# A change to a kernel

A Trainium2 kernel in raw Bass. Each change is traced through the code before it is run; then its result is given, and at the end why.

## The inputs

From the reference program:

~~~python
kernel_name = 'mk_recurrent_d2_jaxref_r4_91b905'
~~~

The reference program's inputs, by name, type and shape:

~~~text
L0_attn_x: float32 [4, 2048, 256]
L0_attn_w_qkv: float32 [768, 256]
L0_attn_w_out: float32 [256, 256]
L0_attn_b_out: float32 [256]
L0_ffn_gate_w: float32 [16, 256]
L0_ffn_We1: float32 [16, 127, 256]
L0_ffn_be1: float32 [16, 127]
L0_ffn_We3: float32 [16, 127, 256]
L0_ffn_be3: float32 [16, 127]
L0_ffn_We2: float32 [16, 255, 128]
L0_ffn_be2: float32 [16, 255]
L0_ffn_Ws1: float32 [255, 256]
L0_ffn_bs1: float32 [255]
L0_ffn_Ws3: float32 [255, 256]
L0_ffn_bs3: float32 [255]
L0_ffn_Ws2: float32 [255, 256]
L0_ffn_bs2: float32 [255]
L1_attn_W_q: float32 [256, 256]
L1_attn_W_k: float32 [256, 256]
L1_attn_W_v: float32 [256, 256]
L1_attn_W_o: float32 [256, 256]
L1_attn_gn_weight: float32 [256]
L1_attn_gn_bias: float32 [256]
L1_ffn_w_gate: float32 [704, 256]
L1_ffn_w_up: float32 [704, 256]
L1_ffn_w_down: float32 [256, 704]
~~~

## The kernel

This version passes the check below. Parts that the changes do not touch are left out, as marked.

~~~python
from contextlib import ExitStack
import math
import numpy as np
import concourse.bass as bass
from concourse import mybir
ALU = mybir.AluOpType
ACT = mybir.ActivationFunctionType
AX = mybir.AxisListType.X
F32, F16, BF16, I32 = mybir.dt.float32, mybir.dt.float16, mybir.dt.bfloat16, mybir.dt.int32
P = 128
D = 256
C = D // P
BATCH, SEQ = 4, 2048
TOK = BATCH * SEQ
TILES = TOK // P
TB = SEQ // P
G = 4
GROUPS = TILES // G
H, DH = 16, 16
E, TOPK = 16, 2
INTER = 127
# ... lines 22 to 34 left out
Y_SCALE, ST_SCALE = 2.0 ** -4, 2.0 ** -8
WS = 64.0
EPS_LN, EPS_T, EPS_DEN, EPS_GN = 1e-5, 1e-6, 1e-6, 1e-5
LAG = 2
EXPERT_TILES = 2
# ... lines 40 to 67 left out
    def __init__(self, n, slot, pair, slot4=None):
        self.n, self.slot, self.pair, self.slot4 = n, slot, pair, slot4
def done4(t):
    return t.n + 5
def done(t):
    return t.n + (LAG + 1)
def prev(t):
    return t.n + LAG
def free(t):
    return t.n + 1
# ... lines 78 to 112 left out
class Phase(ExitStack):
# ... lines 114 to 121 left out
    def sb(self, name, shape, dt=F32):
        return self.enter_context(self.nc.sbuf_tensor(f"{self.name}_{name}", shape, dt))
# ... lines 124 to 126 left out
    def sems(self, names):
        return [self.sem(n) for n in names.split()]
    def slot_sems(self, name):
        return [self.sem(f"{name}{u}") for u in range(LAG)]
def prime(eng, *sems):
    for s in sems:
        eng.sem_inc(s, LAG)
def through(eng, passed):
    eng.sem_inc(passed, 1)
def split3(pe, out, lhs, rhs, first, last):
    pairs = ((0, 0), (1, 0), (0, 1))
    for n, (a, b) in enumerate(pairs):
        mm = pe.matmul(out, lhs[a], rhs[b], start=first and n == 0, stop=last and n == 2,
                       skip_group_check=True)
    return mm
class SplitWeights:
    def __init__(self, ph, loads, jobs, stages=None):
# ... lines 144 to 146 left out
        self.const, self.hi, self.lo = ph.sems("wconst whi wlo")
# ... lines 148 to 154 left out
    def act_split(self, act):
        for stage, ready, (_, hi, _) in zip(self.stages, self.landed_at, self.jobs):
            act.wait_ge(ready, 16)
            act.activation(hi, stage[:], ACT.Copy, scale=WS).then_inc(self.hi, 1)
    def dve_split(self, dve):
        for n, (stage, (_, hi, lo)) in enumerate(zip(self.stages, self.jobs)):
            dve.wait_ge(self.hi, n + 1)
            dve.scalar_tensor_tensor(lo, stage[:], WS, hi, ALU.mult, ALU.subtract).then_inc(self.lo, 1)
# ... lines 163 to 170 left out
class Quant:
    MAGIC = 2.0 ** 22
    LEAST = 1.5 * 2.0 ** 22
    def __init__(self, ph, name, width, scale, work=None, rstep=None):
        self.width, self.blocks, self.scale_out = width, width // BLK, scale
        sb = lambda n, w, dt=F32: ph.sb(f"{name}_{n}", [P, LAG, w], dt)
# ... lines 177 to 186 left out
        (self.am, self.st, self.rs, self.v, self.mg, self.up, self.q, self.xq, self.hi, self.lo, self.filled) = (
            ph.sem(f"{name}_{n}") for n in "amax step rstep v magic up q xq hi lo filled".split())
# ... lines 189 to 220 left out
    def act_magic(self, act, t):
# ... lines 222 to 224 left out
        act.activation(self.big[:, u], self.work[u], ACT.Abs, scale=self.MAGIC).then_inc(self.mg, 1)
    def dve_round(self, dve, t):
        u = t.slot
        dve.wait_ge(self.mg, done(t))
        dve.scalar_tensor_tensor(self.work[u], self.big[:, u], self.LEAST, self.work[u],
                                 ALU.max, ALU.subtract).then_inc(self.up, 1)
    def dve_grid(self, dve, t):
        u = t.slot
        dve.wait_ge(self.up, done(t))
        dve.scalar_tensor_tensor(self.work[u], self.big[:, u], self.LEAST, self.work[u],
                                 ALU.max, ALU.subtract).then_inc(self.q, 1)
# ... lines 236 to 242 left out
    def act_hi(self, act, t, out):
        act.wait_ge(self.xq, done(t))
        act.activation(out, self.shaped(t, out), ACT.Copy, scale=self.scale_out).then_inc(self.hi, 1)
    def low(self, eng, t, hi, lo):
        eng.wait_ge(self.hi, done(t))
        if self.scale_out == 1:
            eng.tensor_tensor(lo, self.shaped(t, hi), hi, ALU.subtract).then_inc(self.lo, 1)
        else:
            eng.scalar_tensor_tensor(lo, self.shaped(t, hi), self.scale_out, hi, ALU.mult, ALU.subtract).then_inc(self.lo, 1)
# ... lines 252 to 262 left out
class QuantApart(QuantLeast):
# ... lines 264 to 272 left out
    def act_magic(self, act, t):
# ... lines 274 to 276 left out
        act.activation(self.big[:, u], self.work[u], ACT.Abs, scale=self.MAGIC).then_inc(self.mg, 1)
    def dve_grid(self, dve, t):
        u = t.slot
        dve.wait_ge(self.up, done(t))
        dve.scalar_tensor_tensor(self.big[:, u], self.big[:, u], self.LEAST, self.work[u],
                                 ALU.max, ALU.subtract).then_inc(self.q, 1)
# ... lines 283 to 289 left out
class WeightRounding:
# ... lines 291 to 294 left out
    def __init__(self, ph, ps, w_dram, ident, GU, DN):
# ... lines 296 to 302 left out
        self.s_turn, self.s_evac = ph.sems("wturn wevac")
        self.bank = ps[:, 7, :].bitcast(F16)
# ... lines 305 to 311 left out
        both = 2 * FF // P
# ... lines 313 to 361 left out
    def act_evacuate(self, act, n):
# ... lines 363 to 367 left out
        act.activation(dst, src, ACT.Copy).then_inc(self.s_evac, 1)
def phase_norm_ffn(nc, ps, x_dram, mhalf, xT_all, xq_T, GU, DN, W1, apart, loads, jobs):
    half, both, K, U = FF // 2, 2 * FF // P, 11, 2
    PAIRS = TILES // U
    with Phase(nc, "ffn") as ph:
# ... lines 373 to 380 left out
        th = ph.sb("th", [P, LAG, 2, half])
# ... lines 382 to 398 left out
        s_sum, s_sq, s_ve, s_rstd, s_shift, s_xn, s_hi, s_lo, s_pass = ph.sems(
            "sum sq ve rstd shift xn hi lo pass")
        s_up, s_th, s_h = ([ph.sem(f"{n}{k}") for k in range(2)] for n in ("up", "th", "h"))
        s_upc, s_down, s_g, s_const, s_whi, s_wlo, s_least, s_away = ph.sems("upc down g const whi wlo least away")
# ... lines 403 to 436 left out
        def _(pe):
# ... lines 438 to 455 left out
            def down(t):
                pe.wait_ge(s_hT[t.slot], landed(t))
                pe.wait_ge(s_g, prev(t))
                for c in range(both + FFC):
                    ins = pe.matmul(down_ps, hT[:, t.slot, c % both], DN[:, c], start=c == 0,
                                    stop=c == both + FFC - 1, skip_group_check=True)
# ... lines 462 to 464 left out
        def _(act):
            prime(act, s_sum, s_sq, s_xn, s_hi, *s_th, s_upc, s_g)
            fq.prime_act(act)
            nq.prime_act(act)
            def row_sums(p):
# ... lines 470 to 472 left out
                for k in range(U):
                    ins = act.activation(junk[:, k], xin[:, p.slot, k], ACT.Copy, accum_out=sums[:, p.slot, k:k + 1])
                ins.then_inc(s_sum, 1)
            def row_squares(p):
# ... lines 477 to 479 left out
                for k in range(U):
                    ins = act.activation(junk[:, k], xin[:, p.slot, k], ACT.Square, bias=away[:, p.slot, k:k + 1],
                                         accum_out=squares[:, p.slot, k:k + 1])
                ins.then_inc(s_sq, 1)
            def normalise(p):
# ... lines 485 to 487 left out
                for k in range(U):
                    ins = act.activation(xn[:, p.slot, k], xin[:, p.slot, k], ACT.Identity,
                                         scale=rstd[:, p.slot, k:k + 1], bias=shift[:, p.slot, k:k + 1])
                ins.then_inc(s_xn, 1)
            def upper(p):
                act.wait_ge(s_xn, done(p))
                act.wait_ge(s_turn[p.slot], slot_free(p))
                act.activation(x16[:, p.slot, :, 0:D], xn[:, p.slot], ACT.Copy).then_inc(s_hi, 1)
# ... lines 496 to 498 left out
            def sigmoid(k):
                def stage(t):
                    act.wait_ge(s_up[k], done(t))
                    act.wait_ge(s_h[k], free(t))
                    act.activation(th[:, t.slot, k], gate[k], ACT.Silu, scale=1 / WS).then_inc(s_th[k], 1)
                return stage
            def up_copy(t):
                act.wait_ge(s_up[0], done(t))
                act.activation(up0[:, t.slot], upp[0], ACT.Copy, scale=1 / WS).then_inc(s_upc, 1)
# ... lines 508 to 510 left out
            def output(t):
                act.wait_ge(s_down, done(t))
                out = as_float32(xq_T)[:, bass.ds(t.n, 1)].rearrange("p o d -> p (o d)")
                act.activation(out, down_ps, ACT.Silu, scale=1 / WS).then_inc(s_g, 1)
            def weights_hi(t):
                for n, job in enumerate(jobs):
                    if isinstance(t.n, int) and t.n == TILES - 9 + 6 * n:
                        act.wait_ge(s_stage[n], 16)
                        act.activation(job[1], stage, ACT.Copy, scale=WS).then_inc(s_whi, 1)
# ... lines 520 to 524 left out
        def _(dve):
            prime(dve, s_h[1])
# ... lines 527 to 533 left out
            def swish(t):
# ... lines 535 to 537 left out
                dve.scalar_tensor_tensor(h[:, u, half:FF], th[:, u, 1], 1 / WS, upp[1],
# ... lines 539 to 543 left out
            def weights_lo(t):
                for n, job in enumerate(jobs):
                    if isinstance(t.n, int) and t.n == TILES - 9 + 6 * n:
                        dve.wait_ge(s_whi, n + 1)
                        dve.scalar_tensor_tensor(job[2], stage, WS, job[1], ALU.mult, ALU.subtract).then_inc(s_wlo, 1)
# ... lines 549 to 564 left out
        def _(pool):
            prime(pool, s_ve, s_away, s_rstd, s_shift, s_lo, s_h[0])
            fq.prime_low(pool)
            nq.prime_low(pool)
            def mean(p):
                pool.wait_ge(s_sum, done(p))
                pool.wait_ge(s_sq, free(p))
                through(pool, s_pass)
                pool.tensor_scalar(away[:, p.slot], sums[:, p.slot], -1 / D, None, ALU.mult).then_inc(s_away, 1)
            def rsqrt(p):
                pool.wait_ge(s_sq, done(p))
                through(pool, s_pass)
# ... lines 577 to 583 left out
            def part_lo(p):
                pool.wait_ge(s_hi, done(p))
                pool.tensor_tensor(x16[:, p.slot, :, D:2 * D], xn[:, p.slot], x16[:, p.slot, :, 0:D],
                                   ALU.subtract).then_inc(s_lo, 1)
            def quantised_lo(p):
                nq.low(pool, p, q16[:, p.slot, :, 0:D], q16[:, p.slot, :, D:2 * D])
            def swish(t):
# ... lines 591 to 594 left out
                pool.tensor_tensor(h[:, u, 0:half], th[:, u, 0], up0[:, u], ALU.mult).then_inc(s_h[0], 1)
# ... lines 596 to 602 left out
def phase_front(nc, ps, x_dram, ident, mhalf, mhalf8, xT_all, x16_dram, gate, scores, loads, jobs, consts, w_lo, w_hi,
# ... lines 604 to 606 left out
    with Phase(nc, "front") as ph:
# ... lines 608 to 624 left out
        cnt, pad, pinc, offset = (ph.sb(n, [P, E]) for n in ("cnt", "pad", "pinc", "offset"))
        cmp, te = ph.sb("cmp", [P, EXPERT_TILES, E]), ph.sb("te", [P, EXPERT_TILES])
# ... lines 627 to 630 left out
        (s_fill, s_stats, s_mv, s_ve, s_rstd, s_shift, s_xn, s_hi, s_lo, s_tr, s_eva, s_evd, s_gate, s_m, s_z, s_exp,
         s_sum, s_rsum, s_sc) = ph.sems("fill stats mv ve rstd shift xn hi lo tr eva evd gate m z exp sum rsum sc")
        (s_step, s_hit, s_cnt, s_last, s_choice, s_share, s_beyond, s_zero, s_bout, s_bin, s_digits,
         s_word) = ph.sems("step hit cnt last choice share beyond zero bout bin digits word")
# ... lines 635 to 675 left out
        def _(pool):
            for dst, value in ((mhalf[:, 0:G], -0.5), (mhalf8[:], -0.5), (mhalf[:, G:2 * G], 0.5)):
                pool.memset(dst, value).then_inc(s_fill, 1)
            pool.wait_ge(s_fill, 3)
# ... lines 680 to 688 left out
            def part_lo(t):
                pool.wait_ge(s_hi, t.n + 1)
                pool.tensor_tensor(x16[:, t.n % 4, :, D:2 * D], xn[:, t.slot], x16[:, t.n % 4, :, 0:D],
                                   ALU.subtract).then_inc(s_lo, 1)
# ... lines 693 to 699 left out
            pool.tensor_tensor(m1[:], m1[:], w1[:], ALU.subtract).then_inc(s_share, 1)
            pool.tensor_tensor(m2[:], m2[:], w2[:], ALU.subtract).then_inc(s_share, 1)
# ... lines 702 to 711 left out
        def _(act):
            def evacuate(t):
                act.wait_ge(s_tr, t.n + 1)
                act.activation(half(t, 0), trans[t.n % 3][0], ACT.Copy).then_inc(s_eva, 1)
            def exponent(t):
                act.wait_ge(s_z, t.n + 1)
                if t.n >= LAG:
                    act.wait_ge(s_sc, t.n - 1)
                act.activation(pexp[:, t.slot], z[:, t.slot], ACT.Exp, scale=1 / WS).then_inc(s_exp, 1)
            def normalise(t):
# ... lines 722 to 724 left out
                for k in range(G):
                    ins = act.activation(xn[:, t.slot, k], xin[:, t.n % 4, k], ACT.Identity,
                                         scale=rstd[:, t.slot, k:k + 1], bias=shift[:, t.slot, k:k + 1])
                ins.then_inc(s_xn, 1)
            def part_hi(t):
# ... lines 730 to 733 left out
                act.activation(x16[:, t.n % 4, :, 0:D], xn[:, t.slot], ACT.Copy).then_inc(s_hi, 1)
# ... lines 735 to 739 left out
        def _(pe):
# ... lines 741 to 752 left out
            def route(t):
# ... lines 754 to 757 left out
                if t.n >= LAG:
                    pe.wait_ge(s_z, t.n - 1)
                for k in range(G):
                    for c in range(C):
                        xk = xT_all[:, t.n * G + k]
                        ins = split3(pe, logits[t.slot][:, k], (xk[:, c], xk[:, C + c]),
# ... lines 764 to 777 left out
        def _(dve):
# ... lines 779 to 802 left out
            def largest(t):
# ... lines 804 to 809 left out
                dve.tensor_tensor(z[:, u], logits[u], m[:, u].unsqueeze(2).to_broadcast([P, G, E]),
                                  ALU.subtract).then_inc(s_z, 1)
# ... lines 812 to 866 left out
            step(dve.tensor_tensor(cnt[:], ends, starts, ALU.subtract))
# ... lines 868 to 878 left out
            step(dve.tensor_reduce(te[:], cmp[:], AX, ALU.add))
            step(dve.tensor_scalar(te[:], te[:], float(E - 1), None, ALU.min))
            dve.scalar_tensor_tensor(digits[:, 0:1], te[:, 1:2], float(E), te[:, 0:1], ALU.mult, ALU.add).then_inc(s_digits, 1)
            step(dve.tensor_tensor(offset[:], pinc[:], pad[:], ALU.subtract))
            step(dve.tensor_tensor(offset[:], offset[:], starts, ALU.subtract))
            dve.wait_ge(s_cnt, 2)
            step(dve.tensor_tensor(pos[:], rank, count[:, 1:].rearrange("p (e n) -> p e n", n=TILES), ALU.add))
            step(dve.tensor_tensor(pos[:], pos[:], offset[:].unsqueeze(2).to_broadcast([P, E, TILES]), ALU.add))
            step(dve.tensor_tensor(cand[:], pos[:], hit16[:], ALU.mult))
            folded(ALU.max, cand, rest, b, every)
            step(dve.tensor_copy(pos_hi[:], b[:]))
            dve.wait_ge(s_share, 6)
            folded(ALU.add, cand, pos, a, every)
            step(dve.tensor_tensor(pos_lo[:], a[:], b[:], ALU.subtract))
            dve.wait_ge(s_word, 1)
            dve.tensor_copy(tile_expert[:], words)
def phase_dense(nc, ps, xT_all, w0, bias, ones2, half, kv_sum, pos_lo, pos_hi, x16_dram, slots_dram, z_dram, e_dram, E16, late, s_zeroed):
# ... lines 896 to 902 stand in the diff
        u1 = ph.sb("u1", [P, LAG, SINTER])
        rows = late[:, LAG * 2 * D * 2 + 4 * 2 * D:LAG * 2 * D * 2 + 4 * 2 * D + 4 * 2 * D * 2].bitcast(F32).rearrange(
            "p (u k d) -> p u k d", u=4, k=2)
        hs = [rows[:, u, 0] for u in range(4)]
        zs = [rows[:, (u + ZLAG) % 4, 1] for u in range(4)]
        hs16 = ph.sb("hs16", [P, 4, 2, D], F16)
        hT = ph.sb("hT", [P, 4, 2 * C, P], F16)
        x16 = late[:, LAG * 2 * D * 2:LAG * 2 * D * 2 + 4 * 2 * D].rearrange("p (u k) -> p u k", u=4)
        junk = late[:, 0:LAG * 2 * D * 2].bitcast(F32).rearrange("p (u k d) -> p u k d", u=LAG, k=2)
        sums2, se = ph.sb("sums2", [P, LAG, 2]), ph.sb("se", [P, LAG, 2])
# ... lines 913 to 920 stand in the diff
        s_ehi, s_elo = ph.sems("ehi elo")
        s_eload = [ph.sem(f"eload{u}") for u in range(4)]
        def quarter(k):
            return slice(k * EQ, min((k + 1) * EQ, EW))
        kvp = [ps[:, u, :] for u in range(LAG)]
        shp = [ps[:, 2 + u, :] for u in range(LAG)]
        sums = [ps[:, 4 + u, 0:C * (P + 2)].rearrange("p (c m) -> p c m", c=C) for u in range(2)]
        zp = [ps[:, 6 + u, 0:s2] for u in range(LAG)]
        block = ph.enter_context(nc.Block())
        @block.sync
        def _(sp):
# ... lines 932 to 935 left out
            def turn(t):
                sp.wait_ge(s_hlo, done(t))
                if t.n >= 4:
                    sp.wait_ge(s_z, t.n - 4 + LAG + 1)
                sp.dma_start_transpose(hT[:, t.n % 4], hs16[:, t.n % 4].rearrange("p k d -> p (k d)")
                                       ).then_inc(s_hT[t.n % 4], 16)
            def store(t):
                sp.wait_ge(s_zc, done(t))
                sp.wait_ge(s_time, t.n + ZLAG + LAG + 1)
                sp.dma_start(token_tiles(z_dram)[t.n], zs[t.n % 4]).then_inc(s_store[t.n % 4], 16)
            def expert_load(t):
                if t.n >= 4:
                    sp.wait_ge(s_elo, t.n - 3)
                at = quarter(t.n % 4)
                sp.dma_start(e_stage[:, t.n % 4, 0:at.stop - at.start], e_dram[t.n // 4][:, at]).then_inc(s_eload[t.n % 4], 16)
            unrolled(TILES, [(7, turn), (0, rows_in), (11, expert_load), (12, store)])
            for u in range(4):
                sp.wait_ge(s_store[u], 16 * (TILES // 4))
# ... lines 954 to 973 stand in the diff
                batch, first = t.n // TB, t.n % TB == 0
                if first and batch >= 2:
                    pe.wait_ge(s_kvadd, batch - 1)
                for c in range(C):
                    keys = [k16[:, t.slot, part, c * P:(c + 1) * P] for part in range(2)]
                    vals = [v16[:, t.slot, part, c, 0:P + 1] for part in range(2)]
                    for n, (x, y) in enumerate(((0, 0), (1, 0), (0, 1))):
                        ins = pe.matmul(sums[batch % 2][:, c, 0:P + 1], keys[x], vals[y], start=c == 0 and n == 0 and first,
                                        stop=n == 2, skip_group_check=True)
                ins.then_inc(s_kvs, 1)
            def down(t):
                pe.wait_ge(s_hT[t.slot4], 16 * (t.n // 4) + 16)
                pe.wait_ge(s_zc, free(t))
                pe.wait_ge(s_zsq, free(t))
                for c in range(C):
                    split3(pe, zp[t.slot], (hT[:, t.slot4, c], hT[:, t.slot4, C + c]),
                           (w0("s2", c, 0), w0("s2", c, 1)), c == 0, False)
                pe.matmul(zp[t.slot], ones2[:], bias("s2"), start=False, stop=True,
                          skip_group_check=True).then_inc(s_z, 1)
            unrolled(TILES, [(7, down), (3, kv_product), (0, project)], 4)
        @block.scalar
# ... lines 995 to 1000 stand in the diff
                act.wait_ge(s_kvs, free(t))
                act.activation(v16[:, u, 0, :, 0:P], kvp[u][:, D:2 * D].rearrange("p (c m) -> p c m", c=C),
                               ACT.Copy, scale=1 / WS).then_inc(s_vhi, 1)
                act.wait_ge(s_kp, free(t))
                act.activation(kr[:, u], kvp[u][:, 0:D], ACT.Relu, scale=-1 / WS).then_inc(s_kr, 1)
                act.wait_ge(s_sh, done(t))
# ... lines 1007 to 1017 stand in the diff
                act.activation(junk[:, t.slot, 0, 0:SINTER], hs[t.slot4][:, 1:D], ACT.Square,
                               accum_out=ss[t.slot]).then_inc(s_sq, 1)
            def hidden_hi(t):
                act.wait_ge(s_time, done(t))
                act.wait_ge(s_hT[t.slot4], 16 * (t.n // 4))
                act.activation(hs16[:, t.slot4, 0], hs[t.slot4], ACT.Copy).then_inc(s_hhi, 1)
            def z_out(t):
                act.wait_ge(s_z, done(t))
                act.wait_ge(s_store[t.slot4], 16 * (t.n // 4))
                act.activation(zs[t.slot4][:, 1:D], zp[t.slot], ACT.Copy, scale=1 / WS).then_inc(s_zc, 1)
                act.wait_ge(s_time, t.n + ZLAG + 1)
                act.wait_ge(s_zsq, free(t))
                act.activation(junk[:, t.slot, 1, 0:OUTW], zp[t.slot], ACT.Square, scale=1 / WS,
                               accum_out=ssz[t.slot]).then_inc(s_zsq, 1)
            def expert_hi(t):
                at = quarter(t.slot4)
                act.wait_ge(s_eload[t.slot4], 16 * (t.n // 4) + 16)
                part = E16[:, bass.ds(t.n // 4, 1), 0, at].rearrange("p o k -> p (o k)")
                act.activation(part, e_stage[:, t.slot4, 0:at.stop - at.start], ACT.Copy, scale=WS).then_inc(s_ehi, 1)
# ... lines 1037 to 1052 stand in the diff
                if not isinstance(t.n, int) or t.n >= 4:
                    dve.wait_ge(s_hhi, t.n - 4 + LAG + 1)
# ... lines 1055 to 1066 stand in the diff
            def add_sums(t):
                if t.n % TB == TB - 1:
                    dve.wait_ge(s_kvs, done(t))
                    dve.tensor_copy(kv_sum[:, t.n // TB, :, 0:P + 1], sums[t.n // TB % 2][:, :, 0:P + 1]).then_inc(s_kvadd, 1)
            def expert_lo(t):
                at = quarter(t.n % 4)
                dve.wait_ge(s_ehi, t.n + 1)
                hi, lo = (E16[:, t.n // 4, k, at] for k in range(2))
                dve.scalar_tensor_tensor(lo, e_stage[:, t.n % 4, 0:at.stop - at.start], WS, hi, ALU.mult,
                                         ALU.subtract).then_inc(s_elo, 1)
            unrolled(TILES, [(4, add_sums), (3, hidden_lo), (2, key_lo), (1, elementwise), (11, expert_lo)], 4)
        @block.gpsimd
        def _(pool):
            prime(pool, s_te, s_time)
            pool.memset(sums2[:], 0.0).then_inc(s_zfill, 1)
            pool.wait_ge(s_zfill, 1)
            def times(n):
                u, z = n % LAG, n - ZLAG
                pool.wait_ge(s_te, n + 1)
                if n < TILES:
                    pool.wait_ge(s_sq, n + LAG + 1)
                    if n >= 4:
                        pool.wait_ge(s_hlo, n - 4 + LAG + 1)
                if z >= 0:
                    pool.wait_ge(s_zsq, z + LAG + 1)
                    pool.wait_ge(s_store[z % 4], 16 * (z // 4))
                through(pool, s_pass)
                pool.tensor_scalar(se[:, u], sums2[:, u], 1.0, EPS_T, ALU.add, ALU.max).then_inc(s_te, 1)
                pool.wait_ge(s_te, n + LAG + 1)
                first = 0 if n < TILES else 1
                pool.tensor_tensor(rows[:, n % 4, first:2, 0], se[:, u, first:2], half[:, first:2], ALU.pow).then_inc(s_time, 1)
            def scatter(t):
                pool.wait_ge(s_x16[t.n % 4], 16 * (t.n // 4) + 16)
                through(pool, s_pass)
# ... lines 1101 to 1111 left out
def phase_experts(nc, ps, E16, B16, ones2, power, tile_expert, slots_dram, rows_dram, late, kv_sum, kvm16, blocks, heads):
# ... lines 1113 to 1115 left out
    with Phase(nc, "experts") as ph:
        gT = ph.sb("gT", [P, 3, 2 * C, 2 * U, P], F16)
        th, u1 = ph.sb("th", [P, LAG, U, INTER]), ph.sb("u1", [P, LAG, U, INTER])
# ... lines 1119 to 1127 left out
        (s_up, s_th, s_u, s_s, s_sq, s_te, s_time, s_hhi, s_hlo, s_down, s_oc, s_osq, s_teo, s_one, s_pass,
         s_step) = ph.sems("up th u s sq te time hhi hlo down oc osq teo one pass step")
# ... lines 1130 to 1135 left out
        def _(sp):
# ... lines 1137 to 1144 left out
            def turn_hidden(t):
                sp.wait_ge(s_hlo, done(t))
# ... lines 1147 to 1158 left out
        def _(pool):
            prime(pool, s_time)
            pool.wait_ge(s_one, 1)
            def times(n):
                u, o = n % LAG, n - OLAG
                if n < count:
                    pool.wait_ge(s_te, n + LAG + 1)
                    if n >= 4:
                        pool.wait_ge(s_hlo, n - 4 + LAG + 1)
# ... lines 1168 to 1170 left out
                through(pool, s_pass)
# ... lines 1172 to 1176 left out
        def _(pe):
            prime(pe, s_up, s_down)
# ... lines 1179 to 1192 left out
            def project(t):
                pe.wait_ge(s_gT[t.slot4 // 2 % 3], 16 * (t.n // 6) + 16)
                pe.wait_ge(s_s, free(t))
                for k in range(U):
                    e = held["project"][k]
                    w = lambda part, at, n: E16[:, bass.ds(e, 1), part, at:at + n].rearrange("p o n -> p (o n)")
                    for c in range(C):
                        split3(pe, hp[t.slot][:, k], (rowsT(t, c, k), rowsT(t, C + c, k)),
                               (w(0, c * up, up), w(1, c * up, up)), c == 0, False)
                    ins = pe.matmul(hp[t.slot][:, k], ones2[:], B16[:, bass.ds(e * EB, up)], start=False, stop=True,
                                    skip_group_check=True)
                ins.then_inc(s_up, 1)
            def down(t):
                pe.wait_ge(s_hT[t.slot4 % 4], 16 * (t.n // 4) + 16)
                pe.wait_ge(s_osq, free(t))
                for k in range(U):
                    e = held["down"][k]
                    w = lambda part: E16[:, bass.ds(e, 1), part, C * up:C * up + OUTW].rearrange("p o n -> p (o n)")
                    split3(pe, op[t.slot][:, k], (hT[:, t.slot4 % 4, 0, k], hT[:, t.slot4 % 4, 1, k]), (w(0), w(1)), True, False)
                    ins = pe.matmul(op[t.slot][:, k], ones2[:], B16[:, bass.ds(e * EB + up, OUTW)], start=False,
                                    stop=True, skip_group_check=True)
# ... lines 1214 to 1216 left out
        def _(act):
            prime(act, s_th, s_hhi, s_oc, s_osq)
            def gate(t):
                act.wait_ge(s_up, done(t))
                act.wait_ge(s_u, free(t))
                act.activation(th[:, t.slot], hp[t.slot][:, :, 0:INTER], ACT.Tanh, scale=0.5 / WS).then_inc(s_th, 1)
            def hidden_hi(t):
                act.wait_ge(s_time, done(t))
                act.wait_ge(s_hT[t.slot4], 16 * (t.n // 4))
                act.activation(hs16[:, t.slot4, 0], hs[t.slot4], ACT.Copy).then_inc(s_hhi, 1)
            def output(t):
# ... lines 1228 to 1231 left out
                act.activation(os[t.slot4][:, :, 1:D], op[t.slot], ACT.Copy, scale=1 / WS).then_inc(s_oc, 1)
                for k in range(U):
                    ins = act.activation(junk_o[:, t.slot, k, 0:OUTW], op[t.slot][:, k], ACT.Square, scale=1 / WS,
# ... lines 1235 to 1238 left out
        def _(dve):
            prime(dve, s_u, s_s, s_sq, s_hlo, s_te, s_teo)
# ... lines 1241 to 1250 left out
            dve.tensor_tensor(kvm16[:, :, 1], masked[:], kvm16[:, :, 0], ALU.subtract)
            def square(t):
                dve.wait_ge(s_s, done(t))
                dve.wait_ge(s_te, free(t))
# ... lines 1255 to 1260 left out
            def hidden_clamp(t):
                dve.wait_ge(s_sq, done(t))
                dve.wait_ge(s_time, free(t))
                dve.tensor_scalar(se[:, t.slot, 0], ss[:, t.slot], 1.0, EPS_T, ALU.add, ALU.max).then_inc(s_te, 1)
# ... lines 1265 to 1268 left out
            def hidden(t):
                u = t.slot
                dve.wait_ge(s_th, done(t))
                dve.scalar_tensor_tensor(u1[:, u], th[:, u], 1.0, hp[u][:, :, 0:INTER], ALU.add, ALU.mult).then_inc(s_u, 1)
                dve.wait_ge(s_u, done(t))
                if not isinstance(t.n, int) or t.n >= 4:
                    dve.wait_ge(s_hhi, t.n - 4 + LAG + 1)
                dve.scalar_tensor_tensor(hs[t.slot4][:, :, 1:width], u1[:, u], 0.5 / WS / WS, hp[u][:, :, INTER:up],
                                         ALU.mult, ALU.mult).then_inc(s_s, 1)
            def hidden_lo(t):
                dve.wait_ge(s_hhi, done(t))
                dve.tensor_tensor(hs16[:, t.slot4, 1], hs[t.slot4], hs16[:, t.slot4, 0], ALU.subtract).then_inc(s_hlo, 1)
# ... lines 1281 to 1285 left out
def phase_attend_combine(nc, ps, xT_all, wq, B_out, ones2, ident, kvm16, x_dram, w_fp4, GU, DN, z_dram, rows_dram,
                         w_lo, w_hi, pos_lo, pos_hi, x1_dram):
    U, ROWS, SECOND, OUTS = 2, 6, 2, 3
    N, count = U * P, TILES // U
    with Phase(nc, "both") as ph:
        qe, qp = (ph.sb(n, [P, LAG, C, N]) for n in "qe qp".split())
# ... lines 1292 to 1297 left out
        s_q, s_qn, s_qe, s_qp, s_qhi, s_qlo, s_num, s_den, s_rden, s_o, s_ohi, s_olo, s_out, s_log = ph.sems(
            "q qn qe qp qhi qlo num den rden o ohi olo out log")
# ... lines 1300 to 1307 left out
        headsq, ss, diff, norm = (small(n) for n in "headsq ss diff norm".split())
# ... lines 1309 to 1314 left out
        s_fill, s_grow, s_growth, s_first, s_sqr, s_diff, s_max, s_norm = ph.sems("fill grow growth first sqr diff max norm")
        s_weight, s_ob, s_y1, s_y2, s_y3, s_gate, s_sg, s_x1 = ph.sems("weight ob y1 y2 y3 gate sg x1")
# ... lines 1317 to 1374 left out
        def _(pe):
            prime(pe, s_q, s_num, s_out)
            def queries(t):
                x = xT_all[:, t.n * U:(t.n + 1) * U]
                pe.wait_ge(s_qp, free(t))
                for j in range(C):
                    for c in range(C):
                        w = [wq("q", c, part, j * P, P) for part in range(2)]
                        for n, (a, b) in enumerate(((0, 0), (1, 0), (0, 1))):
                            ins = pe.matmul(qps[t.slot][:, j], w[a], x[:, :, b * C + c], start=c == 0 and n == 0 and j == 0,
                                            stop=c == C - 1 and n == 2, skip_group_check=True)
                ins.then_inc(s_q, 1)
            def numerators(t):
# ... lines 1388 to 1390 left out
                for k in range(U):
                    for c in range(C):
                        kv = [kvm16[:, t.n // (TB // U), part, c] for part in range(2)]
                        for n, (a, b) in enumerate(((0, 0), (1, 0), (0, 1))):
                            ins = pe.matmul(nps[:, k, c], q16[:, t.slot, a, c, k * P:(k + 1) * P], kv[b],
                                            start=c == 0 and n == 0, stop=n == 2, skip_group_check=True)
                ins.then_inc(s_num, 1)
            def output(t):
# ... lines 1399 to 1401 left out
                for k in range(U):
                    for c in range(C):
                        split3(pe, ops[t.n % OUTS][:, k], (oT[:, t.slot, k, c], oT[:, t.slot, k, C + c]),
                               (wq("out", c, 0), wq("out", c, 1)), c == 0, False)
                    ins = pe.matmul(ops[t.n % OUTS][:, k], ones2[:], B_out[:], start=False, stop=True,
                                    skip_group_check=True)
# ... lines 1408 to 1415 left out
        def _(pool):
            prime(pool, s_olo)
            pool.memset(power[:], -0.5).then_inc(s_fill, 1)
            pool.wait_ge(s_fill, 1)
            def out_lo(t):
                pool.wait_ge(s_ohi, done(t))
                pool.tensor_tensor(o16[:, t.slot, :, 1], o[:, t.slot], o16[:, t.slot, :, 0], ALU.subtract).then_inc(s_olo, 1)
# ... lines 1423 to 1455 left out
        def _(act):
            prime(act, s_qn, s_qe, s_qhi, s_ohi)
            weights.fq.prime_act(act)
            act.wait_ge(s_log, 1)
            def negative(t):
                act.wait_ge(s_q, done(t))
                act.wait_ge(s_qp, free(t))
                act.activation(qe[:, t.slot], qps[t.slot], ACT.Relu, scale=-1 / WS).then_inc(s_qn, 1)
                act.wait_ge(s_qn, done(t))
                act.activation(qe[:, t.slot], qe[:, t.slot], ACT.Exp, scale=-1.0, bias=log_ws[:]).then_inc(s_qe, 1)
            def query_hi(t):
                act.wait_ge(s_qp, done(t))
                act.wait_ge(s_num, free(t))
                act.activation(q16[:, t.slot, 0], qp[:, t.slot], ACT.Copy, scale=1 / WS).then_inc(s_qhi, 1)
            def out_hi(t):
# ... lines 1471 to 1473 left out
                act.activation(o16[:, t.slot, :, 0], o[:, t.slot], ACT.Copy).then_inc(s_ohi, 1)
            def second_weighted(t):
                act.wait_ge(s_gb[t.n % SECOND], G * lap(t, SECOND))
                for g in range(G):
                    n = t.n * G + g
                    rows = ob[:, t.n % SECOND, g]
                    ins = act.activation(rows, rows, ACT.Copy, scale=w_hi[:, n:n + 1])
# ... lines 1481 to 1488 left out
            def gate(t, i):
                act.wait_ge(s_norm, i - 1)
                for g in range(G):
                    ins = act.activation(y[:, t.n % ROWS, g], y[:, t.n % ROWS, g], ACT.Silu,
                                         scale=norm[:, (i - 1) % LAG, 2, g:g + 1])
# ... lines 1494 to 1523 left out
        def _(dve):
            prime(dve, s_qp, s_qlo, s_den, s_rden, s_o)
            dve.memset(log_ws[:], float(np.log(WS))).then_inc(s_log, 1)
# ... lines 1527 to 1532 left out
            def query_lo(t):
# ... lines 1534 to 1536 left out
                dve.scalar_tensor_tensor(q16[:, u, 1], qp[:, u], 1 / WS, q16[:, u, 0], ALU.mult, ALU.subtract).then_inc(s_qlo, 1)
# ... lines 1538 to 1585 left out
            def result(t, half):
# ... lines 1587 to 1589 left out
                dve.scalar_tensor_tensor(rows, ops[pair % OUTS], 1 / WS, rows, ALU.mult, ALU.mult).then_inc(s_sg, 1)
# ... lines 1591 to 1595 left out
            def inner(i):
                u = i % LAG
                pairs = [(k, group(i - 1 - k)) for k in (1, 2) if group(i - 1 - k)]
                for k, t in pairs:
                    dve.wait_ge((s_y2, s_y3)[k - 1], t.n + 1)
                    time = y[:, t.n % ROWS, :, 0]
# ... lines 1602 to 1607 left out
                dve.tensor_tensor(diff[:, u, which], headsq[:, u, which], ss[:, u, which], ALU.subtract).then_inc(s_diff, 1)
# ... lines 1609 to 1639 left out
def prime_wrap(eng, *sems):
    for s in sems:
        eng.sem_inc(s, WRAP)
def phase_retention(nc, ps, xT_all, w1, tables, ident, ystat, yT_all, late):
    parity, causal, kdecay, qdecay, sdecay, keep_state = tables
    DIAG, U = 2 * D + DH, 3
    with Phase(nc, "ret") as ph:
# ... lines 1647 to 1659 left out
        (s_fill, s_zero, s_kv, s_q, s_vhi, s_vlo, s_kd, s_qd, s_kdhi, s_kdlo, s_qhi, s_qlo, s_turn, s_kx, s_u, s_t0, s_r1,
         s_t1, s_r0, s_sthi, s_stlo, s_s, s_p, s_phi, s_plo, s_y, s_yev, s_stat, s_pass, s_spass) = ph.sems(
# ... lines 1662 to 1678 left out
        def _(sp):
            def spread(t):
                sp.wait_ge(s_y, ago(t, 3))
                through(sp, s_spass)
                sp.wait_ge(s_vlo, after(t))
# ... lines 1684 to 1691 left out
        def _(pe):
            prime_wrap(pe, s_kv, s_q, s_turn, s_u, s_s, s_y)
            def scores(t):
# ... lines 1695 to 1701 left out
                for c in range(C):
                    for s in range(SUBS):
                        for n, (a, b) in enumerate(passes):
                            for r in range(4):
                                rows = slice(32 * r, 32 * r + 32)
                                col = (s * C + c) * SUB
                                ins = pe.matmul(sps[:, r, col:col + SUB],
# ... lines 1709 to 1711 left out
                                                skip_group_check=True)
                ins.then_inc(s_s, 1)
# ... lines 1714 to 1723 left out
            def updates(t):
                pe.wait_ge(s_vhi, after(t))
                pe.wait_ge(s_vlo, after(t))
# ... lines 1727 to 1739 left out
                ins.then_inc(s_u, 1)
# ... lines 1741 to 1769 left out
            def project(t):
                x = xT_all[:, bass.ds(t.n, 1)].rearrange("p o c m -> p (o c) m")
                pe.wait_ge(s_vlo, ago(t, 3))
# ... lines 1773 to 1791 left out
        def _(act):
            prime_wrap(act, s_vhi, s_kdhi, s_qhi, s_kx, s_phi, s_sthi, s_yev)
            act.wait_ge(s_zero, 2)
            def keep_result(t):
                act.wait_ge(s_y, after(t))
                act.activation(yT_all[:, bass.ds(t.n, 1)].rearrange("p o c m -> p (o c) m"), yps, ACT.Copy,
                               scale=1 / Y_SCALE).then_inc(s_yev, 1)
            def values(t):
                u = t.slot4
                act.wait_ge(s_kv, after(t))
                act.wait_ge(s_u, ago(t, 3))
# ... lines 1803 to 1808 left out
            def keys_T(t):
                act.wait_ge(s_turn, after(t))
                act.wait_ge(s_s, ago(t, 3))
# ... lines 1812 to 1816 left out
            def keys_hi(t):
                act.wait_ge(s_kd, after(t))
                act.wait_ge(s_u, ago(t, 3))
                act.wait_ge(s_turn, ago(t, 3))
                act.activation(kd16[:, t.slot4, 0], kd[:, t.slot4], ACT.Copy).then_inc(s_kdhi, 1)
            def queries_hi(t):
                act.wait_ge(s_qd, after(t))
                act.wait_ge(s_y, ago(t, 3))
                act.activation(q16[:, t.slot4, 0], qd[:, t.slot4], ACT.Copy).then_inc(s_qhi, 1)
            def scores_hi(t):
                act.wait_ge(s_p, after(t))
                act.wait_ge(s_y, ago(t, 3))
                act.activation(p16[:, t.slot4, 0], pm[:, t.slot4], ACT.Copy).then_inc(s_phi, 1)
# ... lines 1830 to 1916 left out
def phase_output(nc, ps, ystat, gn, blocks32, mhalf, yT_all, w1, x1_dram, g1_all, out_dram, late):
    BC, ROWS, TURNED = BATCH * C, 6, 3
    with Phase(nc, "out") as ph:
# ... lines 1920 to 1998 left out
        def _(act):
            act.wait_ge(s_affine, 1)
            def normalise(t):
# ... lines 2002 to 2005 left out
                for c in range(C):
                    ins = act.activation(yn[:, u, c], yT_all[:, t.n * G:(t.n + 1) * G, c], ACT.Identity,
                                         scale=affine[:, 0, b * C + c:b * C + c + 1], bias=affine[:, 1, b * C + c:b * C + c + 1])
# ... lines 2009 to 2023 left out
def program(nc, a):
# ... lines 2025 to 2030 left out
    with Phase(nc, "all") as keep:
        ps = keep.enter_context(nc.psum_tensor("ps", [P, 8, 512], F32))
        ident = keep.sb("ident", [P, P], F16)
        ones2 = keep.sb("ones2", [P, P], F16)
# ... lines 2035 to 2042 left out
        with Phase(nc, "moe0") as keep0:
# ... lines 2044 to 2048 left out
            with Phase(nc, "l0") as l0:
# ... lines 2050 to 2055 left out
                with Phase(nc, "l0moe") as l0moe:
# ... lines 2057 to 2059 left out
                    def bias(name):
                        at, width = BIAS[name]
                        return B16[:, at:at + width]
                    def w0(name, c, part, lo=0, n=None):
                        at, width = PACK[name]
                        return W[:, c, part, at + lo:at + lo + (width if n is None else n)]
# ... lines 2066 to 2115 left out
        phase_norm_ffn(nc, ps, x1_dram, mhalf, xT_all, xq_T, GU, DN, W1, apart, [(dst, a[name]) for dst, name in tables],
                       [(a["w_pack1"][c], W1[:, c, 0], W1[:, c, 1]) for c in range(C)])
# ... lines 2118 to 2120 left out
def host_layout(i):
# ... lines 2122 to 2167 left out
    ones2 = np.zeros((P, P), np.float16)
    ones2[0] = ones2[32] = 1
# ... lines 2170 to 2182 left out
~~~

## The check

Each version is built for the chip and then run in the instruction-level simulator with its race detector on. The run must end, and the outputs must be finite and agree with the reference within bounds. A version can fail by a data race, a semaphore race, a deadlock, NaN or inf, wrong values, a read of memory that it has not written, or a refusal by the build. The simulator fills memory that was never written with NaN and refuses most reads of bytes that still belong to an earlier tile. The race detector takes semaphore waits and drains, with what follows from them, as order. Queue order serves between TensorE's matmuls and transposes, except in the row-tile case below; on another engine it does not order a compute instruction's write after an earlier compute instruction's read, whatever the distance. It also counts as data races, when nothing orders them, two engines on one PSUM bank and 32-partition quadrant, reads included; two matmuls from different row tiles of one tiling mode into one bank and quadrant; and two Pool instructions in which different Q7 cores both read or both write the same 16 partitions, the cores being counted from each operand's start partition. A wait on an engine's compute instruction covers its earlier compute instructions. Most reads of SBUF or PSUM bytes last written under another tensor's name are refused, padding included.

## Change 1, to the kernel above

~~~diff
--- before.py
+++ after.py
@@ -896,7 +896,8 @@
     s13, s2 = 2 * SINTER, OUTW
     ZLAG = 6
     with Phase(nc, "dense") as ph:
-        ke, kr, kp, kmax = (ph.sb(n, [P, LAG, D]) for n in "ke kr kp kmax".split())
+        ke, kr, kp = (ph.sb(n, [P, LAG, D]) for n in "ke kr kp".split())
+        offset, lift = ph.sb("offset", [P, s13]), ph.sb("lift", [P, 1])
         k16 = ph.sb("k16", [P, LAG, 2, D], F16)
         v16 = ph.sb("v16", [P, LAG, 2, C, P + 2], F16)
         th = ph.sb("th", [P, LAG, SINTER])
@@ -913,8 +914,8 @@
         ss = [sums2[:, u, 0:1] for u in range(LAG)]
         ssz = [sums2[:, (u + ZLAG) % LAG, 1:2] for u in range(LAG)]
         (s_kv, s_sh, s_ke, s_kr, s_vhi, s_th, s_vlo, s_kp, s_u, s_s, s_khi, s_sq, s_klo, s_time, s_hhi, s_hlo,
-         s_kvs, s_kvadd, s_z, s_zc, s_zsq, s_fill, s_pass, s_te, s_zfill, s_kmax) = ph.sems(
-            "kv sh ke kr vhi th vlo kp u s khi sq klo time hhi hlo kvs kvadd z zc zsq fill pass te zfill kmax")
+         s_kvs, s_kvadd, s_z, s_zc, s_zsq, s_fill, s_pass, s_te, s_zfill, s_given, s_kept, s_laid) = ph.sems(
+            "kv sh ke kr vhi th vlo kp u s khi sq klo time hhi hlo kvs kvadd z zc zsq fill pass te zfill given kept laid")
         s_hT, s_x16, s_scat = ([ph.sem(f"{n}{u}") for u in range(4)] for n in ("hT", "x16", "scat"))
         s_store = [ph.sem(f"store{u}") for u in range(4)]
         e_stage = ph.sb("e_stage", [P, 4, EQ])
@@ -954,20 +955,22 @@
         @block.tensor
         def _(pe):
             prime(pe, s_kv, s_sh, s_kvs, s_z)
-            pe.wait_ge(s_fill, 2)
+            pe.wait_ge(s_fill, 3)
+            for u in range(LAG):
+                ins = pe.matmul(shp[u][:, 0:s13], ones2[:], bias("s13"), start=True, stop=True, skip_group_check=True)
+            ins.then_inc(s_given, 1)
             def xk(t, c):
                 x = xT_all[:, bass.ds(t.n, 1)].rearrange("p o c m -> p (o c) m")
                 return x[:, c], x[:, C + c]
             def project(t):
-                pe.wait_ge(s_kmax, free(t))
+                pe.wait_ge(s_kp, free(t))
                 for c in range(C):
                     ins = split3(pe, kvp[t.slot], xk(t, c), (w0("kv", c, 0), w0("kv", c, 1)), c == 0, c == C - 1)
                 ins.then_inc(s_kv, 1)
-                pe.wait_ge(s_s, free(t))
+                pe.wait_ge(s_laid, free(t))
                 for c in range(C):
-                    split3(pe, shp[t.slot][:, 0:s13], xk(t, c), (w0("s13", c, 0), w0("s13", c, 1)), c == 0, False)
-                pe.matmul(shp[t.slot][:, 0:s13], ones2[:], bias("s13"), start=False, stop=True,
-                          skip_group_check=True).then_inc(s_sh, 1)
+                    ins = split3(pe, shp[t.slot][:, 0:s13], xk(t, c), (w0("s13", c, 0), w0("s13", c, 1)), False, c == C - 1)
+                ins.then_inc(s_sh, 1)
             def kv_product(t):
                 pe.wait_ge(s_klo, done(t))
                 pe.wait_ge(s_vlo, done(t))
@@ -995,6 +998,7 @@
         def _(act):
             prime(act, s_vhi, s_ke, s_kr, s_th, s_khi, s_sq, s_hhi, s_zc, s_zsq)
             act.wait_ge(s_zfill, 1)
+            act.wait_ge(s_fill, 3)
             def nonlinear(t):
                 u = t.slot
                 act.wait_ge(s_kv, done(t))
@@ -1007,11 +1011,11 @@
                 act.wait_ge(s_u, free(t))
                 act.activation(th[:, u], shp[u][:, 0:SINTER], ACT.Tanh, scale=0.5 / WS).then_inc(s_th, 1)
                 act.wait_ge(s_kr, done(t))
-                act.activation(ke[:, u], kr[:, u], ACT.Exp, scale=-1.0).then_inc(s_ke, 1)
+                act.activation(ke[:, u], kr[:, u], ACT.Exp, scale=-1.0, bias=lift[:]).then_inc(s_ke, 1)
             def key_hi(t):
                 act.wait_ge(s_kp, done(t))
                 act.wait_ge(s_kvs, free(t))
-                act.activation(k16[:, t.slot, 0], kp[:, t.slot], ACT.Copy).then_inc(s_khi, 1)
+                act.activation(k16[:, t.slot, 0], kp[:, t.slot], ACT.Copy, scale=1 / WS).then_inc(s_khi, 1)
                 act.wait_ge(s_s, done(t))
                 act.wait_ge(s_time, free(t))
                 act.wait_ge(s_sq, free(t))
@@ -1037,16 +1041,19 @@
             pipeline(act, TILES, [(8, z_out), (3, hidden_hi), (2, key_hi), (1, nonlinear), (10, expert_hi)], 4)
         @block.vector
         def _(dve):
-            prime(dve, s_vlo, s_kmax, s_kp, s_u, s_s, s_klo, s_hlo)
+            prime(dve, s_vlo, s_laid, s_kp, s_u, s_s, s_klo, s_hlo)
             dve.memset(v16[:, :, 0, :, P:P + 2], 1.0).then_inc(s_fill, 1)
             dve.memset(v16[:, :, 1, :, P:P + 2], 0.0).then_inc(s_fill, 1)
-            dve.wait_ge(s_fill, 2)
+            dve.memset(lift[:], math.log(WS)).then_inc(s_fill, 1)
+            dve.wait_ge(s_fill, 3)
+            dve.wait_ge(s_given, 1)
+            dve.tensor_copy(offset[:], shp[1][:, 0:s13]).then_inc(s_kept, 1)
+            dve.wait_ge(s_kept, 1)
             def elementwise(t):
                 u = t.slot
                 dve.wait_ge(s_kr, done(t))
                 dve.scalar_tensor_tensor(v16[:, u, 1, :, 0:P], kvp[u][:, D:2 * D].rearrange("p (c m) -> p c m", c=C),
                                          1 / WS, v16[:, u, 0, :, 0:P], ALU.mult, ALU.subtract).then_inc(s_vlo, 1)
-                dve.scalar_tensor_tensor(kmax[:, u], kvp[u][:, 0:D], 1 / WS, kr[:, u], ALU.mult, ALU.add).then_inc(s_kmax, 1)
                 dve.wait_ge(s_th, done(t))
                 dve.scalar_tensor_tensor(u1[:, u], th[:, u], 1.0, shp[u][:, 0:SINTER], ALU.add, ALU.mult).then_inc(s_u, 1)
                 dve.wait_ge(s_u, done(t))
@@ -1055,12 +1062,16 @@
                 dve.scalar_tensor_tensor(hs[t.slot4][:, 1:D], u1[:, u], 0.5 / WS / WS, shp[u][:, SINTER:s13],
                                          ALU.mult, ALU.mult).then_inc(s_s, 1)
                 dve.wait_ge(s_ke, done(t))
-                dve.wait_ge(s_kmax, done(t))
                 dve.wait_ge(s_khi, free(t))
-                dve.tensor_tensor(kp[:, u], kmax[:, u], ke[:, u], ALU.add).then_inc(s_kp, 1)
+                dve.wait_ge(s_klo, free(t))
+                dve.scalar_tensor_tensor(kp[:, u], kvp[u][:, 0:D], 0.0, ke[:, u], ALU.max, ALU.add).then_inc(s_kp, 1)
+                if t.n + LAG < TILES:
+                    dve.wait_ge(s_s, done(t))
+                    dve.tensor_copy(shp[u][:, 0:s13], offset[:]).then_inc(s_laid, 1)
             def key_lo(t):
                 dve.wait_ge(s_khi, done(t))
-                dve.tensor_tensor(k16[:, t.slot, 1], kp[:, t.slot], k16[:, t.slot, 0], ALU.subtract).then_inc(s_klo, 1)
+                dve.scalar_tensor_tensor(k16[:, t.slot, 1], kp[:, t.slot], 1 / WS, k16[:, t.slot, 0], ALU.mult,
+                                         ALU.subtract).then_inc(s_klo, 1)
             def hidden_lo(t):
                 dve.wait_ge(s_hhi, done(t))
                 dve.tensor_tensor(hs16[:, t.slot4, 1], hs[t.slot4], hs16[:, t.slot4, 0], ALU.subtract).then_inc(s_hlo, 1)
~~~

### Trace

1. The hunks in order.
   - Buffers: `kmax` goes; `offset` [P, s13] and `lift` [P, 1] arrive.
   - Semaphores: `s_kmax` goes; `s_given`, `s_kept` and `s_laid` arrive.
   - TensorE start: `s_fill` target 2 becomes 3, and two bias matmuls go into `shp[0]`, `shp[1]` (banks 2, 3).
   - `project`: the waits become `s_kp` and `s_laid`; the bias matmul goes and the `shp` group has no start flag.
   - ScalarE start: `s_fill` >= 3 is added. `Exp` takes `bias=lift[:]`; `key_hi` takes `scale=1 / WS`.
   - VectorE start: memset of `lift`, wait on `s_given`, copy of `shp[1]` into `offset`.
   - `elementwise`: `kp` comes straight from `kvp`, and `offset` is copied back to `shp[u]`.
   - `key_lo`: `kp` is scaled by 1/WS.

2. Space and shapes. `kmax` held 2*256*4 = 2048 bytes per partition. `hs[..][:, 1:D]` is 255 wide and is formed from u1 of width SINTER, so SINTER = 255, s13 = 510 and `offset` is 2040 bytes. `lift` adds one small padded row. Growth is negligible. 510 fp32 columns fit one 2 KiB bank.

3. Does accumulation onto a value written by VectorE work here? The Trainium skill (PSUM) says that VectorE writes neither set nor clear `has_written`, and that a matmul without the start flag adds where the bit is set. The initial matmuls carry `start=True` over columns 0:510 in banks 2 and 3, so those bits are set. Other groups use banks 0, 1 (`kvp`), 4, 5 (`sums`) and 6, 7 (`zp`), so no later start clears them. The `offset` copied back into the bank is then added to. The arithmetic holds: bias first, then the six products.

4. Arithmetic of the key. `kr` = relu(-x), with x = kvp/64. `ke` = exp(-kr + log 64) = 64 exp(-kr). `kp` = max(kvp, 0) + ke = 64 (max(x, 0) + exp(-kr)). `k16` high takes `kp`/64, and the low part takes `kp`/64 minus high. This equals the old value. `lift` is memset before the third `s_fill` increment, and ScalarE waits for 3. The key instruction has one PSUM input, `kvp`, which is legal for VectorE.

5. Reuse of `kvp`. `project(t)` now waits `s_kp` >= t+1. With the primed 2, that means the `kp` instructions of tiles up to t-2 have finished. That VectorE instruction reads `kvp` last; the `v16` read precedes it on VectorE, and the ScalarE reads precede `s_kr`, on which VectorE waited. For t = 2 the target 3 needs tile 0's `kp`. At t = 2047-style late trips the form is unchanged; the last tile is 63. Closed by the `s_kp` wait.

6. Reuse of `kp`. `elementwise(t)` waits `s_khi` >= t+1 and `s_klo` >= t+1, so the readers for t-2 are done. The schedule gives `key_lo` offset 2 and `elementwise` offset 1, so `key_lo(t-2)` is already issued on VectorE. No self-deadlock follows.

7. Steady state of `shp`. For tile t the copy-back waits `s_s` >= t+3, which follows the reads by both VectorE instructions; ScalarE's Tanh read precedes `s_th`. `project(2)` waits `s_laid` >= 3, so tile 0's copy-back is complete. A middle trip, t = 30, waits for 31 = 2 + 29 copies, tiles 0 to 28. Tile 63 needs 64 = 2 + 62, tiles 0 to 61, which is exactly the range allowed by `t.n + LAG < TILES`. The steady state is ordered.

8. Correction to step 5: TILES = 8192/128 = 64, so "2047" names no trip; the last is 63, and the argument stands.

9. The first trips of `shp`. VectorE runs `prime(dve, s_vlo, s_laid, s_kp, ...)` first: `s_laid` = 2 and `s_kp` = 2 at once. Then come three memsets, `dve.wait_ge(s_given, 1)`, and `dve.tensor_copy(offset[:], shp[1][:, 0:s13])` with `s_kept`. TensorE meanwhile waits only `s_fill` >= 3, issues the two bias matmuls and goes on to `project(0)`. It waits `s_kp` >= 1 and `s_laid` >= 1, both met by priming, and writes `shp[0]`, bank 2. This is not the bank that is copied.

10. Is `project(1)` held until the copy out of `shp[1]` is over? Its waits are `s_kp` >= free(1) = 2 and `s_laid` >= 2. Both are met by the priming, which precedes the copy on VectorE. `s_kept` is waited on by VectorE alone. In the TensorE list, `kv_product` has offset 3 and `down` offset 7, so at step 1 no `s_klo` or `s_vlo` wait has been passed that would imply the copy. The first wait that does is `project(2)`'s `s_kp` >= 3, after `project(1)` is issued.

11. The consequence. `project(1)` issues `split3(pe, shp[t.slot][:, 0:s13], ...)` into bank 3, columns 0:510, all quadrants, while VectorE's read of the same bytes has no wait between. The twelve matmuls of `project(0)` and the six of `kvp[1]` only make the copy likely to be early; elapsed time is not order. The skill's PSUM page also counts a TensorE write and a VectorE read on one bank and quadrant as a collision. If the matmul did land first, `offset` would carry tile 1's products.

12. The other start-up edges. The bias matmul to `shp[1]` precedes the copy through `s_given`, placed on the last matmul. `offset` is read only after `s_kept` >= 1. `ones2` and `bias("s13")` were operands of the removed matmul. No cycle appears: `s_given` depends on `s_fill`, which depends only on unconditional memsets. The three `s_fill` increments come from one engine and every wait is for the full 3.

13. Weighing. Arithmetic, accumulation bits, space and steady reuse hold. The unordered pair is the first copy of `shp[1]` on VectorE against `project(1)` on TensorE, present on every schedule as a missing wait. The expected first failure is a data race on PSUM bank 3.

Verdict before the run: it fails with a data race (chance of passing: 6 in 100).

### Result

The version failed with a data race.

~~~text
PsumBankConflict: PSUM bank conflict (core 0): DVE READ(ps) and the earlier PE WRITE(ps) both use PSUM bank 3, partitions 0-31, and nothing orders them: the earlier instruction is PE instruction #666 and engine DVE is only synchronized with PE instructions through #647.
Prior Instruction I-2537 :  PE Matmult wait:S[dense_laid]>=2 out=[dt.float32@ps_set+1536:[[4096, 128], [1, 510]]] in=[dt.float16@l0moe_W_set+528:[[5172, 128], [1, 510]], dt.float16@all_xT_all_set+512:[[32768, 128], [1, 128]]] start_tensor_calc=False stop_tensor_calc=False tile_size=(128, 128) tile_position=(0, 0) 
Current Instruction I-5271 : DVE TensorCopy wait:S[dense_given]>=1 out=[dt.float32@dense_offset_set:[[510, 128], [1, 510]]] in=[dt.float32@ps_set+1536:[[4096, 128], [1, 510]]]  update:S[dense_kept]++1
~~~

## Trying a fix

Step 10 found it: `s_kept` holds only VectorE. The message's DVE read I-5271 is the copy of `shp[1]`; the PE write I-2537 is `project(1)`'s, satisfied by primed `dense_laid` >= 2. DVE knows PE through #647, not #666. TensorE must wait for the copy.

~~~diff
--- before.py
+++ after.py
@@ -960,4 +960,5 @@
                 ins = pe.matmul(shp[u][:, 0:s13], ones2[:], bias("s13"), start=True, stop=True, skip_group_check=True)
             ins.then_inc(s_given, 1)
+            pe.wait_ge(s_kept, 1)
             def xk(t, c):
                 x = xT_all[:, bass.ds(t.n, 1)].rearrange("p o c m -> p (o c) m")
~~~

Every `project` now follows the completed copy, so bank 3 is neither written nor collided with while VectorE reads it, and `offset` holds only the bias. The copy needs `s_fill` and `s_given`, both supplied before TensorE's new wait, so no cycle arises. `s_kept` has one increment, so its count is safe. The remaining risk is a later fault hidden by this one, such as accumulation onto the copied bias; the printed waits and start flags argue against it. Chance of passing: 88 in 100.

The patched version passed the check.

The pass confirms that the patch cures the fault: each `project` follows the finished copy, with bank 3 ordered by a completed VectorE instruction. The accumulation onto copied bias also passed in the simulator; the patched version was not run on a chip. The wait is wider than needed: it gives up the overlap of `project(0)` and the `kvp[1]` matmuls, which do not touch `shp[1]`, with the copy. The rest of the change is kept.

## Why change 1 failed

The deciding rule is in the check and in the Trainium skill's PSUM page: two engines on one bank and quadrant need a semaphore between them. Before the change no start-up instruction read `shp`, so priming `project`'s wait freed slots that nothing was using. The page says a chip neither arbitrates nor stalls: an overlap raises `PSUM_COLLISION` and the reader mostly gets wrong data, so `offset` would spoil later tiles. The code permits that overlap.

The trace in hindsight. The forecast was right, by the true cause, and step 10 decided it. Step 8 had already corrected step 5's "2047-style late trips". Step 11 counts the matmuls before the first conflicting one rightly, twelve and six: with that one they make the 19 from #647 to #666. Its "only make the copy likely to be early" was a guess, and the reported schedule has the write first. The patched version's pass supports steps 3, 4 and 7 on arithmetic, accumulation bits and the 62 copies, since it leaves those lines unchanged. Step 2's s13 = 510 is confirmed by the printed width.

To carry over. When a new start-up instruction reads a buffer whose producer is gated by a primed semaphore, check that the producer cannot pass its primed wait before that read has completed, for each slot the priming releases.
